# Full GNN transformer layer in raw Bass: a software-pipelined attention block with float32r hi/lo operand pairs, then a feed-forward and layer-norm block

A Trainium2 kernel in raw Bass, reviewed for correctness before it was run.

## The reference

~~~python
import numpy as np
import jax
import jax.numpy as jnp
def _softmax(x, axis=-1):
    return jax.nn.softmax(x, axis=axis)
def _gelu(x):
    return jax.nn.gelu(x, approximate=True)
def _silu(x):
    return jax.nn.silu(x)
def _sigmoid(x):
    return jax.nn.sigmoid(x)
def _layernorm(x, axis=-1, eps=1e-05):
    m = jnp.mean(x, axis=axis, keepdims=True)
    v = jnp.var(x, axis=axis, keepdims=True)
    return (x - m) / jnp.sqrt(v + eps)
def _scatter_add(tgt, idx, src, axis=0):
    return tgt.at[idx].add(src)
def _segment_sum(src, seg, n):
    return jax.ops.segment_sum(src, seg, n)
kernel_name = 'mk_adj_resnorm_d1_adj_r2_02197a'
def setup_inputs(seed: int=0):
    np.random.seed(seed)
    _w = jnp.asarray
    def _rec_inputs():
        import jax
        import jax.numpy as jnp
        _gk = jax.random.key(seed)
        x = -0.0001538 + 1 * jax.random.normal(jax.random.fold_in(_gk, 1), (16, 512, 384), jnp.float32)
        _w = (1.0 + jnp.arange(512, dtype=jnp.float32)) ** (-0.5)
        _w = _w / _w.mean()
        _pij = jnp.clip(0.0078125 * _w[:, None] * _w[None, :], 0.0, 1.0)
        _a = jax.random.uniform(jax.random.fold_in(_gk, 2), (16, 512, 512)) < _pij
        _a = jnp.logical_or(_a, jnp.swapaxes(_a, -1, -2))
        _a = jnp.logical_or(_a, jnp.eye(512, dtype=bool))
        _af = _a.astype(jnp.float32)
        _af = _af * jax.random.uniform(jax.random.fold_in(_gk, 3), (16, 512, 512), jnp.float32, 0.05, 5.06092)
        adj = _af
        return (x, adj)
    x, adj = _rec_inputs()
    def _L0_gnn_setup():
        import jax, jax.numpy as jnp
        import numpy as np
        D_MODEL = 384
        NHEADS = 8
        D_FF = 1536
        B, N = (8, 512)
        EPS = 1e-06
        def _rmsnorm(x, alpha, gamma):
            x = x * jax.lax.rsqrt(jnp.mean(x * x, axis=-1, keepdims=True) + EPS)
            return alpha * x + gamma
        key = jax.random.key(seed)
        ks = jax.random.split(key, 10)
        d, f = (D_MODEL, D_FF)
        s = 1.0 / np.sqrt(d)
        inp = {'x': jax.random.normal(ks[0], (B, N, d), dtype=jnp.float32), 'attn_bias': jax.random.normal(ks[1], (B, N, N), dtype=jnp.float32), 'wq': jax.random.normal(ks[2], (d, d), dtype=jnp.float32) * s, 'bq': jnp.zeros((d,), jnp.float32), 'wk': jax.random.normal(ks[3], (d, d), dtype=jnp.float32) * s, 'bk': jnp.zeros((d,), jnp.float32), 'wv': jax.random.normal(ks[4], (d, d), dtype=jnp.float32) * s, 'bv': jnp.zeros((d,), jnp.float32), 'wo': jax.random.normal(ks[5], (d, d), dtype=jnp.float32) * s, 'bo': jnp.zeros((d,), jnp.float32), 'w1': jax.random.normal(ks[6], (d, f), dtype=jnp.float32) * s, 'b1': jnp.zeros((f,), jnp.float32), 'w2': jax.random.normal(ks[7], (f, d), dtype=jnp.float32) * (1.0 / np.sqrt(f)), 'b2': jnp.zeros((d,), jnp.float32), 'alpha1': jnp.ones((d,), jnp.float32), 'gamma1': jnp.ones((d,), jnp.float32), 'alpha2': jnp.ones((d,), jnp.float32), 'gamma2': jnp.ones((d,), jnp.float32)}
        return inp
    _L0_gnn_all = _L0_gnn_setup()
    _L0_gnn_in = {k: v for k, v in _L0_gnn_all.items() if k in ('wq', 'bq', 'wk', 'bk', 'wv', 'bv', 'wo', 'bo', 'w1', 'b1', 'w2', 'b2', 'alpha1', 'gamma1', 'alpha2', 'gamma2')}
    del _L0_gnn_all
    return {'x': x, 'adj': adj, 'L0_gnn_wq': _L0_gnn_in['wq'], 'L0_gnn_bq': _L0_gnn_in['bq'], 'L0_gnn_wk': _L0_gnn_in['wk'], 'L0_gnn_bk': _L0_gnn_in['bk'], 'L0_gnn_wv': _L0_gnn_in['wv'], 'L0_gnn_bv': _L0_gnn_in['bv'], 'L0_gnn_wo': _L0_gnn_in['wo'], 'L0_gnn_bo': _L0_gnn_in['bo'], 'L0_gnn_w1': _L0_gnn_in['w1'], 'L0_gnn_b1': _L0_gnn_in['b1'], 'L0_gnn_w2': _L0_gnn_in['w2'], 'L0_gnn_b2': _L0_gnn_in['b2'], 'L0_gnn_alpha1': _L0_gnn_in['alpha1'], 'L0_gnn_gamma1': _L0_gnn_in['gamma1'], 'L0_gnn_alpha2': _L0_gnn_in['alpha2'], 'L0_gnn_gamma2': _L0_gnn_in['gamma2']}
def reference(x, adj, L0_gnn_wq, L0_gnn_bq, L0_gnn_wk, L0_gnn_bk, L0_gnn_wv, L0_gnn_bv, L0_gnn_wo, L0_gnn_bo, L0_gnn_w1, L0_gnn_b1, L0_gnn_w2, L0_gnn_b2, L0_gnn_alpha1, L0_gnn_gamma1, L0_gnn_alpha2, L0_gnn_gamma2):
    import jax
    import jax.numpy as jnp
    def _L0_gnn_ref(x, attn_bias, wq, bq, wk, bk, wv, bv, wo, bo, w1, b1, w2, b2, alpha1, gamma1, alpha2, gamma2):
        import jax, jax.numpy as jnp
        import numpy as np
        D_MODEL = 384
        NHEADS = 8
        D_FF = 1536
        B, N = (8, 512)
        EPS = 1e-06
        def _rmsnorm(x, alpha, gamma):
            x = x * jax.lax.rsqrt(jnp.mean(x * x, axis=-1, keepdims=True) + EPS)
            return alpha * x + gamma
        b, n, d = x.shape
        h = NHEADS
        dh = d // h
        scaling = dh ** (-0.5)
        def split_heads(t):
            return t.reshape(b, n, h, dh).transpose(0, 2, 1, 3)
        q = split_heads(x @ wq + bq)
        k = split_heads(x @ wk + bk)
        v = split_heads(x @ wv + bv)
        scores = jnp.einsum('bhqd,bhkd->bhqk', q, k) * scaling
        scores = scores + attn_bias[:, None, :, :]
        attn = jax.nn.softmax(scores, axis=-1)
        ctx = jnp.einsum('bhij,bhjd->bhid', attn, v)
        ctx = ctx.transpose(0, 2, 1, 3).reshape(b, n, d)
        attn_out = ctx @ wo + bo
        x = _rmsnorm(x + attn_out, alpha1, gamma1)
        ff = jax.nn.silu(x @ w1 + b1) @ w2 + b2
        x = _rmsnorm(x + ff, alpha2, gamma2)
        return x
    x = _layernorm(x + _L0_gnn_ref(x, adj, L0_gnn_wq, L0_gnn_bq, L0_gnn_wk, L0_gnn_bk, L0_gnn_wv, L0_gnn_bv, L0_gnn_wo, L0_gnn_bo, L0_gnn_w1, L0_gnn_b1, L0_gnn_w2, L0_gnn_b2, L0_gnn_alpha1, L0_gnn_gamma1, L0_gnn_alpha2, L0_gnn_gamma2), axis=-1)
    return x
_drawn_inputs = setup_inputs
def setup_inputs(seed=0):
    import zlib
    import numpy as np
    out = dict(_drawn_inputs(seed))
    spreads = {'L0_gnn_bq': (0.0, 0.8),
     'L0_gnn_bk': (0.0, 0.8),
     'L0_gnn_bv': (0.0, 0.1),
     'L0_gnn_bo': (0.0, 0.1),
     'L0_gnn_b1': (0.0, 0.341),
     'L0_gnn_b2': (0.0, 0.1),
     'L0_gnn_alpha1': (1.0, 0.2),
     'L0_gnn_gamma1': (1.0, 0.2),
     'L0_gnn_alpha2': (1.0, 0.2),
     'L0_gnn_gamma2': (1.0, 0.2)}
    factors = {}
    for name, (base, spread) in spreads.items():
        noise = np.random.default_rng([zlib.crc32(name.encode()), seed]).standard_normal(out[name].shape)
        drawn = base * np.exp(spread * noise) if base else spread * noise
        out[name] = jnp.asarray(drawn.astype(out[name].dtype))
    for name, factor in factors.items():
        out[name] = (out[name] * factor).astype(out[name].dtype)
    return out
~~~

## The kernel

A first version; none has passed the check yet.

The kernel computes the layer in two blocks that hand over through `h_after_attention` in DRAM. Attention runs 32 score steps per batch. The previous batch's output projection and the next batch's transposes and Q/K projections are slotted into the same steps through the `FILL` table. Projections, scores and feed-forward products use float32r operands split into a rounded part and a residual, to keep near-fp32 accuracy. Within each block, ordering is by monotonic semaphores, with a prologue turn, a register loop over the middle batches, and drain turns.

~~~python
import concourse.bass as bass
from concourse import mybir
from contextlib import ExitStack
F32 = mybir.dt.float32
F32R = mybir.dt.float32r
ALU = mybir.AluOpType
ACT = mybir.ActivationFunctionType
P = 128
B, N, D, H = 16, 512, 384, 8
DH = D // H
FF = 1536
PAIRS = H // 2
QT = N // P
KC = N // P
DC = D // P
FC = FF // P
HALF = 64
SCALE = float(DH) ** -0.5
RMS_EPS = 1e-6
LN_EPS = 1e-5
BIG = 3.0e38
STEPS = H * QT
PAIR_STEPS = 2 * QT
LAG_T = 9
LAG_V = 12
CTX_AT = 19
FILL = [(5, "V", 0), (7, "V", 1), (9, "V", 2), (11, "V", 3), (13, "W", 0), (14, "W", 1), (15, "X", 0), (16, "W", 2),
        (17, "W", 3), (18, "X", 1), (19, "X", 2), (21, "Q", 0), (23, "K", 0), (25, "Q", 1), (26, "K", 1),
        (28, "Q", 2), (30, "K", 2)]
AT = {(kind, i): s for s, kind, i in FILL}
def pieces(c):
    out, at = [], c * P
    while at < (c + 1) * P:
        h, r = divmod(at, DH)
        rows = min(DH - r, (c + 1) * P - at)
        out.append((h, at - c * P, r, rows))
        at += rows
    return out
STACKS = [2 * len(pieces(c)) for c in range(DC)]
def stacked(b, chunks):
    return 16 * (sum(STACKS) * b + sum(STACKS[:chunks]))
def wait_alone(eng, semaphore, count, passed):
    eng.wait_ge(semaphore, count)
    eng.wait_ge(passed, 1)
def attention(nc, x, adj, wq, bq, wk, bk, wv, bv, wo, bo, alpha1, gamma1, h_dram):
    with ExitStack() as ctx:
        def sb(name, shape, dt=F32):
            return ctx.enter_context(nc.sbuf_tensor(name, shape, dt))
        def ps(name):
            return ctx.enter_context(nc.psum_tensor(name, [P, N], F32))
        def sem(name):
            return ctx.enter_context(nc.semaphore(name))
        ident = sb("ident", [P, P])
        wqh, wql = sb("wqh", [P, DC, D], F32R), sb("wql", [P, DC, D], F32R)
        wkh, wkl = sb("wkh", [P, DC, D], F32R), sb("wkl", [P, DC, D], F32R)
        wvh, wvl = sb("wvh", [P, DC, D], F32R), sb("wvl", [P, DC, D], F32R)
        woh, wol = sb("woh", [P, PAIRS, D], F32R), sb("wol", [P, PAIRS, D], F32R)
        bqs, bks = sb("bqs", [P, DC]), sb("bks", [P, DC])
        bvp = sb("bvp", [P, PAIRS])
        bo_b, alpha_b, gamma_b = sb("bo_b", [P, D]), sb("alpha_b", [P, D]), sb("gamma_b", [P, D])
        x_in = sb("x_in", [P, QT, D])
        x_res = sb("x_res", [P, QT, D])
        xTh, xTl = sb("xTh", [P, DC, N], F32R), sb("xTl", [P, DC, N], F32R)
        q_stage = sb("q_stage", [P, 2, N], F32R)
        k_stage = sb("k_stage", [P, 2, N], F32R)
        q_st = sb("q_st", [2 * DH, H, N], F32R)
        k_st = sb("k_st", [2 * DH, H, 2, N], F32R)
        values = sb("values", [P, KC, D + HALF - DH])
        bias = sb("bias", [P, QT, N])
        probs = sb("probs", [P, 2, PAIR_STEPS, N])
        probsT = sb("probsT", [P, 2, 2, N])
        ctxh, ctxl = sb("ctxh", [P, PAIRS, N], F32R), sb("ctxl", [P, PAIRS, N], F32R)
        res = sb("res", [P, 2, D])
        squares = sb("squares", [P, D])
        h_out = sb("h_out", [P, QT, D])
        neg_max, row_sum, row_inv = sb("neg_max", [P, 16]), sb("row_sum", [P, 16]), sb("row_inv", [P, 16])
        sq_sum, mean_sq, rstd = sb("sq_sum", [P, QT]), sb("mean_sq", [P, QT]), sb("rstd", [P, QT])
        minus_half = sb("minus_half", [P, 1])
        score_ps = [ps(f"score_ps{i}") for i in range(2)]
        probsT_ps = [ps(f"probsT_ps{i}") for i in range(2)]
        ctx_ps = [ps(f"ctx_ps{i}") for i in range(2)]
        fill_ps = [ps(f"fill_ps{i}") for i in range(2)]
        zeroed, ident_ready = sem("zeroed"), sem("ident_ready")
        weights_loaded, consts_loaded = sem("weights_loaded"), sem("consts_loaded")
        weights_hi, weights_lo, bq_scaled = sem("weights_hi"), sem("weights_lo"), sem("bq_scaled")
        x_loaded, x_res_loaded = sem("x_loaded"), sem("x_res_loaded")
        bias_loaded = [sem(f"bias_loaded{i}") for i in range(QT)]
        xT_done, xT_hi, xT_lo = sem("xT_done"), sem("xT_hi"), sem("xT_lo")
        qk_done, qk_hi, qk_lo = sem("qk_done"), sem("qk_hi"), sem("qk_lo")
        q_stacked, k_stacked = sem("q_stacked"), sem("k_stacked")
        v_done, v_ready = sem("v_done"), sem("v_ready")
        scores_ready, scores_read = sem("scores_ready"), sem("scores_read")
        exp_done, inv_ready, probs_ready = sem("exp_done"), sem("inv_ready"), sem("probs_ready")
        probsT_done = sem("probsT_done")
        probsT_ready = [sem("probsT_ready0"), sem("probsT_ready1")]
        ctx_done, ctx_hi, ctx_lo = sem("ctx_done"), sem("ctx_hi"), sem("ctx_lo")
        wo_done, res_biased, res_ready, squared = sem("wo_done"), sem("res_biased"), sem("res_ready"), sem("squared")
        mean_ready, rstd_ready, scaled = sem("mean_ready"), sem("rstd_ready"), sem("scaled")
        h_ready, h_stored = sem("h_ready"), sem("h_stored")
        raw = probs[:, :, :, :].rearrange("p a t n -> p (a t n)")
        raw_w = [raw[:, i * DC * D:(i + 1) * DC * D].rearrange("p (c n) -> p c n", c=DC) for i in range(3)]
        raw_wo = raw[:, 3 * DC * D:(3 * DC + PAIRS) * D].rearrange("p (c n) -> p c n", c=PAIRS)
        SPLITS = [(raw_w[0], wqh, wql, SCALE), (raw_w[1], wkh, wkl, 1.0), (raw_w[2], wvh, wvl, 1.0), (raw_wo, woh, wol, 1.0)]
        N_WEIGHT_DMAS, N_CONST_DMAS = 5, 7
        def rows(a, b):
            return a[bass.ds(b, 1)].rearrange("o (t p) n -> p (o t) n", p=P)
        def turns(eng, turn):
            turn(-1, False, False, True)
            turn(0, False, True, True)
            with eng.Fori(1, B - 1) as b:
                turn(b, True, True, True)
            turn(B - 1, True, True, False)
            turn(B, True, False, False)
        def present(kind, prev, cur, nxt):
            return {"V": cur, "W": prev, "X": nxt, "Q": nxt, "K": nxt}[kind]
        def read_out(kind, i, b):
            return {"V": (v_ready, 4 * b + i + 1), "W": (res_ready, 4 * (b - 1) + i + 1), "X": (xT_lo, 3 * (b + 1) + i + 1),
                    "Q": (qk_lo, 6 * (b + 1) + 2 * i + 1), "K": (qk_lo, 6 * (b + 1) + 2 * i + 2)}[kind]
        def wait_bank(eng, j, b, prev, cur, nxt):
            for k in range(j - 2, -1, -2):
                if present(FILL[k][1], prev, cur, nxt):
                    return eng.wait_ge(*read_out(FILL[k][1], FILL[k][2], b))
            if prev or cur:
                if cur:
                    kind = "K" if j % 2 == 0 else "Q"
                    return eng.wait_ge(*read_out(kind, 2, b - 1))
                last = [f for f in range(len(FILL)) if f % 2 == j % 2 and FILL[f][1] in "VW"][-1]
                return eng.wait_ge(*read_out(FILL[last][1], FILL[last][2], b - 1))
        block = ctx.enter_context(nc.Block())
        @block.sync
        def _(sp):
            for i, w in enumerate((wq, wk, wv)):
                sp.dma_start(raw_w[i], w.rearrange("(c p) n -> p c n", p=P)).then_inc(weights_loaded, 16)
            sp.dma_start(x_in[:], rows(x, 0)).then_inc(x_loaded, 16)
            sp.wait_ge(zeroed, 4)
            wo_v = wo.rearrange("(g h r) n -> h r g n", g=PAIRS, h=2)
            bv_v = bv.rearrange("(g h r) -> h r g", g=PAIRS, h=2)
            for h in range(2):
                sp.dma_start(raw_wo[HALF * h:HALF * h + DH], wo_v[h]).then_inc(weights_loaded, 16)
                sp.dma_start(bvp[HALF * h:HALF * h + DH, :], bv_v[h], allow_slow_non_contiguous=True).then_inc(consts_loaded, 16)
            sp.dma_start(bqs[:], bq.rearrange("(c p) -> p c", p=P), allow_slow_non_contiguous=True).then_inc(consts_loaded, 16)
            sp.dma_start(bks[:], bk.rearrange("(c p) -> p c", p=P), allow_slow_non_contiguous=True).then_inc(consts_loaded, 16)
            for dst, src in ((bo_b, bo), (alpha_b, alpha1), (gamma_b, gamma1)):
                sp.dma_start(dst[:], src.rearrange("(o n) -> o n", o=1).broadcast_to([P, D])).then_inc(consts_loaded, 16)
            for qt in range(QT):
                sp.dma_start(bias[:, qt, :], adj[0, qt * P:(qt + 1) * P, :]).then_inc(bias_loaded[qt], 16)
            def stack(b, c, which):
                first = isinstance(b, int) and b == 0
                sp.wait_ge(qk_lo, 6 * b + 2 * c + (1 if which == "q" else 2))
                if not first:
                    sp.wait_ge(scores_ready, STEPS * (b - 1) + PAIR_STEPS * (c + 2))
                for h, at, r, n in pieces(c):
                    if which == "q":
                        for part in range(2):
                            sp.dma_start(q_st[part * DH + r:part * DH + r + n, h, :].bitcast(F32), q_stage[at:at + n, part, :].bitcast(F32))\
                              .then_inc(q_stacked, 16)
                    else:
                        for copy in range(2):
                            sp.dma_start(k_st[copy * DH + r:copy * DH + r + n, h, :, :].bitcast(F32), k_stage[at:at + n, :, :].bitcast(F32))\
                              .then_inc(k_stacked, 16)
            def store(b, tt):
                sp.wait_ge(h_ready, QT * b + tt + 1)
                sp.dma_start(rows(h_dram, b)[:, tt, :], h_out[:, tt, :]).then_inc(h_stored, 16)
            def prev_stores(b, tts):
                for tt in tts:
                    store(b - 1, tt)
            def run(b, prev, cur, nxt):
                if nxt and cur:
                    sp.wait_ge(xT_done, DC * (b + 1))
                    sp.dma_start(x_in[:], rows(x, b + 1)).then_inc(x_loaded, 16)
                if prev:
                    prev_stores(b, (0, 1))
                if prev and cur:
                    prev_stores(b, (2,))
                    sp.wait_ge(res_ready, QT * b)
                if cur:
                    sp.dma_start(x_res[:], rows(x, b)).then_inc(x_res_loaded, 16)
                if prev:
                    prev_stores(b, (3,) if cur else (2, 3))
                if nxt:
                    stack(b + 1, 0, "q")
                    stack(b + 1, 0, "k")
                    stack(b + 1, 1, "q")
                for qt in range(QT):
                    if nxt and cur:
                        sp.wait_ge(scores_read, STEPS * b + STEPS - PAIR_STEPS + 2 * qt + 2)
                        sp.dma_start(bias[:, qt, :], adj[bass.ds(b + 1, 1), qt * P:(qt + 1) * P, :]
                                     .rearrange("o p n -> (o p) n")).then_inc(bias_loaded[qt], 16)
                    if qt == 0 and nxt:
                        stack(b + 1, 1, "k")
                if nxt:
                    stack(b + 1, 2, "q")
                    stack(b + 1, 2, "k")
            turns(sp, run)
            sp.wait_ge(h_stored, 16 * QT * B)
        @block.gpsimd
        def _(pool):
            pool.memset(ident[:], 0.0).then_inc(zeroed, 1)
            pool.memset(raw_wo, 0.0).then_inc(zeroed, 1)
            pool.memset(bvp[:], 0.0).then_inc(zeroed, 1)
            pool.memset(minus_half[:], -0.5).then_inc(zeroed, 1)
            pool.wait_ge(zeroed, 4)
            pool.affine_select(out=ident[:], in_=ident[:], compare_op=ALU.not_equal, fill=1.0, base=0,
                               pattern=[[-1, P]], channel_multiplier=1).then_inc(ident_ready, 1)
            pool.memset(values[:, :, D:], 0.0).then_inc(ident_ready, 1)
            pool.wait_ge(consts_loaded, 16 * N_CONST_DMAS)
            def run(b, prev, cur, nxt):
                for s in range(STEPS):
                    g = STEPS * b + s
                    if (cur and (s > 0 or prev)) or (prev and s == 0):
                        tile = (s - 1) % STEPS
                        slot, t = tile // PAIR_STEPS % 2, tile % PAIR_STEPS
                        wait_alone(pool, inv_ready, g, zeroed)
                        pool.tensor_scalar(probs[:, slot, t, :], probs[:, slot, t, :],
                                           row_inv[:, slot * PAIR_STEPS + t:slot * PAIR_STEPS + t + 1], 1.0,
                                           ALU.mult, ALU.mult).then_inc(probs_ready, 1)
                    if not prev:
                        continue
                    for tt in range(QT):
                        if s == 4 + 2 * tt:
                            if tt == 0:
                                pool.wait_ge(x_res_loaded, 16 * b)
                            pool.tensor_tensor(x_res[:, tt, :], x_res[:, tt, :], bo_b[:], ALU.add).then_inc(res_biased, 1)
                        if s == AT["W", tt] + 2:
                            wait_alone(pool, squared, QT * (b - 1) + tt + 1, zeroed)
                            pool.tensor_scalar(mean_sq[:, tt:tt + 1], sq_sum[:, tt:tt + 1], 1.0 / D, RMS_EPS,
                                               ALU.mult, ALU.add).then_inc(mean_ready, 1)
                            pool.wait_ge(mean_ready, QT * (b - 1) + tt + 1)
                            pool.tensor_tensor(rstd[:, tt:tt + 1], mean_sq[:, tt:tt + 1], minus_half[:], ALU.pow)\
                                .then_inc(rstd_ready, 1)
                        if s == AT["W", tt] + 4:
                            pool.wait_ge(scaled, QT * (b - 1) + tt + 1)
                            pool.tensor_tensor(h_out[:, tt, :], h_out[:, tt, :], gamma_b[:], ALU.add).then_inc(h_ready, 1)
            turns(pool, run)
        @block.scalar
        def _(act):
            for i, (w, hi, lo, scale) in enumerate(SPLITS):
                act.wait_ge(weights_loaded, 16 * N_WEIGHT_DMAS)
                act.activation(hi[:], w, ACT.Copy, scale=scale).then_inc(weights_hi, 1)
            act.wait_ge(bq_scaled, 1)
            def run(b, prev, cur, nxt):
                for s in range(STEPS):
                    g = STEPS * b + s
                    if cur:
                        slot, t = s // PAIR_STEPS % 2, s % PAIR_STEPS
                        col = slot * PAIR_STEPS + t
                        act.wait_ge(scores_read, g + 1)
                        act.activation(probs[:, slot, t, :], probs[:, slot, t, :], ACT.Exp, bias=neg_max[:, col:col + 1],
                                       scale=-1.0, accum_out=row_sum[:, col:col + 1]).then_inc(exp_done, 1)
                    if s % 2 == LAG_T % 2 and ((cur and s >= LAG_T) or (prev and s < LAG_T)):
                        m0 = (s - LAG_T) // 2
                        act.wait_ge(probsT_done, g - LAG_T + 1)
                        if prev or m0 >= 2:
                            act.wait_ge(ctx_done, KC * PAIRS * b + m0 - 1)
                        act.activation(probsT[:, m0 % 2, 0, :], probsT_ps[0][:], ACT.Copy).then_inc(probsT_ready[0], 1)
                    for at, kind, i in FILL:
                        if s != (at + 1) % STEPS or not present(kind, prev, cur, nxt):
                            continue
                        bank = fill_ps[[f[1:] for f in FILL].index((kind, i)) % 2]
                        if kind == "V":
                            act.wait_ge(v_done, KC * b + i + 1)
                            if prev:
                                act.wait_ge(ctx_done, KC * PAIRS * b - KC + i + 1)
                            act.activation(values[:, i, 0:D], bank[:, 0:D], ACT.Copy).then_inc(v_ready, 1)
                        if kind == "X":
                            act.wait_ge(xT_done, DC * (b + 1) + i + 1)
                            act.activation(xTh[:, i, :], bank[:], ACT.Copy).then_inc(xT_hi, 1)
                        if kind in "QK":
                            stage, col, done = (q_stage, bqs, q_stacked) if kind == "Q" else (k_stage, bks, k_stacked)
                            act.wait_ge(qk_done, 6 * (b + 1) + 2 * i + (1 if kind == "Q" else 2))
                            if i > 0 or cur:
                                act.wait_ge(done, stacked(b + 1, i))
                            act.activation(stage[:, 0, :], bank[:], ACT.Identity, bias=col[:, i:i + 1]).then_inc(qk_hi, 1)
                    for tt in range(QT):
                        if prev and s == AT["W", tt] + 2:
                            act.wait_ge(res_ready, QT * (b - 1) + tt + 1)
                            act.activation(squares[:], res[:, tt % 2, :], ACT.Square, accum_out=sq_sum[:, tt:tt + 1])\
                               .then_inc(squared, 1)
                    if s % PAIR_STEPS == CTX_AT % PAIR_STEPS and ((cur and s >= CTX_AT) or (prev and s < CTX_AT)):
                        g0 = (s - CTX_AT) // PAIR_STEPS
                        act.wait_ge(ctx_done, KC * (PAIRS * b + g0 + 1))
                        if prev and g0 >= 0:
                            act.wait_ge(wo_done, QT * b)
                        act.activation(ctxh[:, g0 % PAIRS, :], ctx_ps[g0 % 2][:], ACT.Identity,
                                       bias=bvp[:, g0 % PAIRS:g0 % PAIRS + 1]).then_inc(ctx_hi, 1)
            turns(act, run)
        @block.vector
        def _(dve):
            dve.wait_ge(consts_loaded, 16 * N_CONST_DMAS)
            dve.tensor_scalar(bqs[:], bqs[:], SCALE, None, ALU.mult).then_inc(bq_scaled, 1)
            for i, (w, hi, lo, scale) in enumerate(SPLITS):
                dve.wait_ge(weights_hi, i + 1)
                dve.scalar_tensor_tensor(lo[:], w, scale, hi[:].bitcast(F32), ALU.mult, ALU.subtract).then_inc(weights_lo, 1)
            dve.wait_ge(bq_scaled, 1)
            dve.wait_ge(weights_lo, len(SPLITS))
            def run(b, prev, cur, nxt):
                for s in range(STEPS):
                    g = STEPS * b + s
                    slot, t = s // PAIR_STEPS % 2, s % PAIR_STEPS
                    if cur:
                        if s < PAIR_STEPS and s % 2 == 0:
                            dve.wait_ge(bias_loaded[t // 2], 16 * (b + 1))
                        dve.wait_ge(scores_ready, g + 1)
                        if prev or s >= 2 * PAIR_STEPS:
                            dve.wait_ge(probsT_done, g - t - PAIR_STEPS - (1 if t % 2 == 0 else 0))
                        dve.wait_ge(zeroed, 1)
                        col = slot * PAIR_STEPS + t
                        dve.tensor_tensor_reduce(out=probs[:, slot, t, :], in0=score_ps[s % 2][:], in1=bias[:, t // 2, :],
                                                 scale=-1.0, scalar=BIG, op0=ALU.add, op1=ALU.min,
                                                 accum_out=neg_max[:, col:col + 1]).then_inc(scores_read, 1)
                    if (cur and (s > 0 or prev)) or (prev and s == 0):
                        tile = (s - 1) % STEPS
                        col = tile % (2 * PAIR_STEPS)
                        dve.wait_ge(exp_done, g)
                        if not (isinstance(b, int) and b == 0 and s <= 2 * PAIR_STEPS):
                            dve.wait_ge(probs_ready, g - 2 * PAIR_STEPS)
                        dve.reciprocal(row_inv[:, col:col + 1], row_sum[:, col:col + 1]).then_inc(inv_ready, 1)
                    if s % 2 != LAG_T % 2 and ((cur and s >= LAG_T) or (prev and s < LAG_T)):
                        m0 = (s - LAG_T) // 2
                        dve.wait_ge(probsT_done, g - LAG_T + 1)
                        if prev or m0 >= 2:
                            dve.wait_ge(ctx_done, KC * PAIRS * b + m0 - 1)
                        dve.tensor_copy(probsT[:, m0 % 2, 1, :], probsT_ps[1][:]).then_inc(probsT_ready[1], 1)
                    for tt in range(QT):
                        if prev and s == AT["W", tt] + 1:
                            bank = fill_ps[[f[1:] for f in FILL].index(("W", tt)) % 2]
                            dve.wait_ge(wo_done, QT * (b - 1) + tt + 1)
                            dve.wait_ge(res_biased, QT * (b - 1) + tt + 1)
                            if tt >= 2:
                                dve.wait_ge(scaled, QT * (b - 1) + tt - 1)
                            dve.tensor_tensor(res[:, tt % 2, :], bank[:, 0:D], x_res[:, tt, :], ALU.add).then_inc(res_ready, 1)
                        if prev and s == AT["W", tt] + 3:
                            dve.wait_ge(rstd_ready, QT * (b - 1) + tt + 1)
                            if not (isinstance(b, int) and b == 1) and tt == 0:
                                wait_stored(dve, b)
                            dve.scalar_tensor_tensor(h_out[:, tt, :], res[:, tt % 2, :], rstd[:, tt:tt + 1], alpha_b[:],
                                                     ALU.mult, ALU.mult).then_inc(scaled, 1)
                    for at, kind, i in FILL:
                        if s != (at + 1) % STEPS or not present(kind, prev, cur, nxt):
                            continue
                        bank = fill_ps[[f[1:] for f in FILL].index((kind, i)) % 2]
                        if kind == "X":
                            dve.wait_ge(xT_hi, DC * (b + 1) + i + 1)
                            dve.tensor_tensor(xTl[:, i, :], bank[:], xTh[:, i, :].bitcast(F32), ALU.subtract).then_inc(xT_lo, 1)
                        if kind in "QK":
                            stage, col = (q_stage, bqs) if kind == "Q" else (k_stage, bks)
                            dve.wait_ge(qk_hi, 6 * (b + 1) + 2 * i + (1 if kind == "Q" else 2))
                            dve.scalar_tensor_tensor(stage[:, 1, :], bank[:], col[:, i:i + 1], stage[:, 0, :].bitcast(F32),
                                                     ALU.add, ALU.subtract).then_inc(qk_lo, 1)
                    if s % PAIR_STEPS == CTX_AT % PAIR_STEPS and ((cur and s >= CTX_AT) or (prev and s < CTX_AT)):
                        g0 = (s - CTX_AT) // PAIR_STEPS
                        dve.wait_ge(ctx_hi, PAIRS * b + g0 + 1)
                        dve.scalar_tensor_tensor(ctxl[:, g0 % PAIRS, :], ctx_ps[g0 % 2][:], bvp[:, g0 % PAIRS:g0 % PAIRS + 1],
                                                 ctxh[:, g0 % PAIRS, :].bitcast(F32), ALU.add, ALU.subtract).then_inc(ctx_lo, 1)
            def wait_stored(eng, b):
                eng.wait_ge(h_stored, 16 * QT * (b - 1))
            turns(dve, run)
        @block.tensor
        def _(pe):
            pe.wait_ge(ident_ready, 2)
            pe.wait_ge(weights_lo, len(SPLITS))
            def product(out, terms):
                for k, (a, b) in enumerate(terms):
                    last = pe.matmul(out, a, b, start=(k == 0), stop=(k == len(terms) - 1))
                return last
            def fill(kind, i, b, bank):
                if kind == "X":
                    if i == 0:
                        pe.wait_ge(x_loaded, 16 * (b + 2))
                    for tt in range(QT):
                        last = pe.transpose(bank[:, tt * P:(tt + 1) * P], x_in[:, tt, i * P:(i + 1) * P], ident[:])
                    last.then_inc(xT_done, 1)
                elif kind in "QK":
                    if i == 0 and kind == "Q":
                        pe.wait_ge(xT_lo, DC * (b + 2))
                    wh, wl = (wqh, wql) if kind == "Q" else (wkh, wkl)
                    cols = slice(i * P, (i + 1) * P)
                    product(bank[:], [t for c in range(DC) for t in ((wh[:, c, cols], xTh[:, c, :]), (wh[:, c, cols], xTl[:, c, :]),
                                                                     (wl[:, c, cols], xTh[:, c, :]))]).then_inc(qk_done, 1)
                elif kind == "V":
                    cols = slice(i * P, (i + 1) * P)
                    product(bank[:, 0:D], [t for c in range(DC) for t in (
                        (xTh[:, c, cols], wvh[:, c, :]), (xTh[:, c, cols], wvl[:, c, :]),
                        (xTl[:, c, cols], wvh[:, c, :]))]).then_inc(v_done, 1)
                else:
                    if i == 0:
                        pe.wait_ge(ctx_lo, PAIRS * b)
                    cols = slice(i * P, (i + 1) * P)
                    product(bank[:, 0:D], [t for c in range(PAIRS) for t in (
                        (ctxh[:, c, cols], woh[:, c, :]), (ctxh[:, c, cols], wol[:, c, :]),
                        (ctxl[:, c, cols], woh[:, c, :]))]).then_inc(wo_done, 1)
            def run(b, prev, cur, nxt):
                for s in range(STEPS):
                    g = STEPS * b + s
                    if cur:
                        pair, t = s // PAIR_STEPS, s % PAIR_STEPS
                        h, qt = 2 * pair + t % 2, t // 2
                        if t == 0:
                            pe.wait_ge(q_stacked, stacked(b, min(pair + 1, DC)))
                            pe.wait_ge(k_stacked, stacked(b, min(pair + 1, DC)))
                        if prev or s >= 2:
                            pe.wait_ge(scores_read, g - 1)
                        product(score_ps[s % 2][:], [(q_st[:, h, qt * P:(qt + 1) * P], k_st[:, h, part, :])
                                                     for part in range(2)]).then_inc(scores_ready, 1)
                    if (cur and s >= LAG_T) or (prev and s < LAG_T):
                        n0 = s - LAG_T
                        g0, t = n0 // PAIR_STEPS, n0 % PAIR_STEPS
                        kc, h = t // 2, t % 2
                        pe.wait_ge(probs_ready, STEPS * b + PAIR_STEPS * g0 + PAIR_STEPS - 1 + h)
                        if prev or n0 >= 2:
                            pe.wait_ge(probsT_ready[h], (STEPS // 2) * b + n0 // 2)
                        for qt in range(QT):
                            last = pe.transpose(probsT_ps[h][:, qt * P:(qt + 1) * P],
                                                probs[:, g0 % 2, 2 * qt + h, kc * P:(kc + 1) * P], ident[:])
                        last.then_inc(probsT_done, 1)
                    if s % 2 == LAG_V % 2 and ((cur and s >= LAG_V) or (prev and s < LAG_V)):
                        m0 = (s - LAG_V) // 2
                        g0, kc = m0 // KC, m0 % KC
                        for h in range(2):
                            pe.wait_ge(probsT_ready[h], (STEPS // 2) * b + m0 + 1)
                        if g0 == 0:
                            pe.wait_ge(v_ready, KC * b + kc + 1)
                        if kc == 0 and (prev or g0 >= 2):
                            pe.wait_ge(ctx_lo, PAIRS * b + g0 - 1)
                        for h in range(2):
                            head = 2 * (g0 % PAIRS) + h
                            last = pe.matmul(ctx_ps[g0 % 2][HALF * h:HALF * (h + 1), :], values[:, kc, head * DH:head * DH + HALF],
                                             probsT[:, kc % 2, h, :], start=(kc == 0), stop=(kc == KC - 1))
                        last.then_inc(ctx_done, 1)
                    for j, (at, kind, i) in enumerate(FILL):
                        if at == s and present(kind, prev, cur, nxt):
                            wait_bank(pe, j, b, prev, cur, nxt)
                            fill(kind, i, b, fill_ps[j % 2])
            turns(pe, run)
def feed_forward(nc, h_dram, x, w1, b1, w2, b2, alpha2, gamma2, out):
    with ExitStack() as ctx:
        def sb(name, shape, dt=F32):
            return ctx.enter_context(nc.sbuf_tensor(name, shape, dt))
        def ps(name):
            return ctx.enter_context(nc.psum_tensor(name, [P, N], F32))
        def sem(name):
            return ctx.enter_context(nc.semaphore(name))
        RAW = 4
        ident = sb("f_ident", [P, P])
        w1h, w1l = sb("w1h", [P, DC, FF], F32R), sb("w1l", [P, DC, FF], F32R)
        w2h, w2l = sb("w2h", [P, FC, D], F32R), sb("w2l", [P, FC, D], F32R)
        raw = sb("raw", [P, RAW, FF])
        b1c = sb("b1c", [P, FC])
        b2_b, alpha_b, gamma_b = sb("b2_b", [P, D]), sb("alpha2_b", [P, D]), sb("gamma2_b", [P, D])
        h_in = sb("h_in", [P, QT, D])
        h_res = sb("h_res", [P, QT, D])
        x_res = sb("f_x_res", [P, QT, D])
        hTh, hTl = sb("hTh", [P, DC, N], F32R), sb("hTl", [P, DC, N], F32R)
        act_f = sb("act_f", [P, 2, N])
        acth, actl = sb("acth", [P, FC, N], F32R), sb("actl", [P, FC, N], F32R)
        res = sb("f_res", [P, 2, D])
        squares = sb("f_squares", [P, D])
        y = sb("y", [P, 2, D])
        o = sb("o", [P, 2, D])
        sq_sum, mean_sq, rstd = sb("f_sq_sum", [P, QT]), sb("f_mean_sq", [P, QT]), sb("f_rstd", [P, QT])
        stats, mean_var = sb("stats", [P, QT, 6]), sb("mean_var", [P, QT, 2])
        var_eps, rstd2 = sb("var_eps", [P, QT]), sb("rstd2", [P, QT])
        minus_half = sb("f_minus_half", [P, 1])
        up_ps = [ps(f"up_ps{i}") for i in range(3)]
        down_ps = [ps(f"down_ps{i}") for i in range(2)]
        hT_ps = [ps(f"hT_ps{i}") for i in range(2)]
        zeroed, ident_ready, consts_loaded = sem("f_zeroed"), sem("f_ident_ready"), sem("f_consts_loaded")
        raw_loaded = [sem(f"raw_loaded{i}") for i in range(RAW)]
        w_hi, w_lo = sem("w_hi"), sem("w_lo")
        h_loaded, x_loaded = sem("h_loaded"), sem("f_x_loaded")
        hT_done, hT_hi, hT_lo = sem("hT_done"), sem("hT_hi"), sem("hT_lo")
        up_done, silu_done, act_hi, act_lo = sem("up_done"), sem("silu_done"), sem("act_hi"), sem("act_lo")
        down_done, res_biased, x_biased = sem("down_done"), sem("f_res_biased"), sem("x_biased")
        res_ready, squared, mean_ready, rstd_ready = sem("f_res_ready"), sem("f_squared"), sem("f_mean_ready"), sem("f_rstd_ready")
        scaled, y_ready, stats_ready, mv_ready = sem("f_scaled"), sem("y_ready"), sem("stats_ready"), sem("mv_ready")
        var_ready, rstd2_ready, o_ready = sem("var_ready"), sem("rstd2_ready"), sem("o_ready")
        o_stored = [sem("o_stored0"), sem("o_stored1")]
        w1_v = w1.rearrange("(c p) n -> p c n", p=P)
        w2_v = w2.rearrange("(f p) n -> p f n", p=P)
        per = FF // D
        PIECES = [(w1_v[:, c, :], w1h[:, c, :], w1l[:, c, :]) for c in range(DC)] + \
                 [(w2_v[:, per * i:per * (i + 1), :], w2h[:, per * i:per * (i + 1), :].rearrange("p f n -> p (f n)"),
                   w2l[:, per * i:per * (i + 1), :].rearrange("p f n -> p (f n)")) for i in range(FC // per)]
        def rows(a, b):
            return a[bass.ds(b, 1)].rearrange("o (t p) n -> p (o t) n", p=P)
        def turns(eng, turn):
            turn(0, True, False)
            with eng.Fori(1, B - 1) as b:
                turn(b, False, False)
            turn(B - 1, False, True)
        block = ctx.enter_context(nc.Block())
        @block.sync
        def _(sp):
            sp.dma_start(h_in[:], rows(h_dram, 0)).then_inc(h_loaded, 16)
            for i, (src, _, _) in enumerate(PIECES):
                if i >= RAW:
                    sp.wait_ge(w_lo, i - RAW + 1)
                dst = raw[:, i % RAW, :]
                if i >= DC:
                    dst = dst.rearrange("p (f n) -> p f n", n=D)
                sp.dma_start(dst, src).then_inc(raw_loaded[i % RAW], 16)
                if i == 0:
                    sp.dma_start(b1c[:], b1.rearrange("(f p) -> p f", p=P), allow_slow_non_contiguous=True).then_inc(consts_loaded, 16)
                    for dst, src in ((b2_b, b2), (alpha_b, alpha2), (gamma_b, gamma2)):
                        sp.dma_start(dst[:], src.rearrange("(o n) -> o n", o=1).broadcast_to([P, D])).then_inc(consts_loaded, 16)
            def store(b, tt):
                sp.wait_ge(o_ready, QT * b + tt + 1)
                sp.dma_start(rows(out, b)[:, tt, :], o[:, tt % 2, :]).then_inc(o_stored[tt % 2], 16)
            def turn(b, first, last):
                if not first:
                    store(b - 1, 3)
                    sp.wait_ge(y_ready, QT * b)
                sp.dma_start(x_res[:], rows(x, b)).then_inc(x_loaded, 16)
                if not last:
                    sp.wait_ge(hT_done, DC * (b + 1))
                    sp.wait_ge(res_biased, QT * (b + 1))
                    sp.dma_start(h_in[:], rows(h_dram, b + 1)).then_inc(h_loaded, 16)
                for tt in range(3):
                    store(b, tt)
            turns(sp, turn)
            store(B - 1, 3)
            for parity in range(2):
                sp.wait_ge(o_stored[parity], 16 * QT // 2 * B)
        @block.gpsimd
        def _(pool):
            pool.memset(ident[:], 0.0).then_inc(zeroed, 1)
            pool.memset(minus_half[:], -0.5).then_inc(zeroed, 1)
            pool.wait_ge(zeroed, 2)
            pool.affine_select(out=ident[:], in_=ident[:], compare_op=ALU.not_equal, fill=1.0, base=0,
                               pattern=[[-1, P]], channel_multiplier=1).then_inc(ident_ready, 1)
            pool.wait_ge(consts_loaded, 64)
            def rstd_1(b, tt):
                wait_alone(pool, squared, QT * b + tt + 1, zeroed)
                pool.tensor_scalar(mean_sq[:, tt:tt + 1], sq_sum[:, tt:tt + 1], 1.0 / D, RMS_EPS,
                                   ALU.mult, ALU.add).then_inc(mean_ready, 1)
                pool.wait_ge(mean_ready, QT * b + tt + 1)
                pool.tensor_tensor(rstd[:, tt:tt + 1], mean_sq[:, tt:tt + 1], minus_half[:], ALU.pow).then_inc(rstd_ready, 1)
            def rstd_2(b, tt):
                wait_alone(pool, mv_ready, QT * b + tt + 1, zeroed)
                pool.tensor_scalar(var_eps[:, tt:tt + 1], mean_var[:, tt, 1:2], LN_EPS, 1.0, ALU.add, ALU.mult)\
                    .then_inc(var_ready, 1)
                pool.wait_ge(var_ready, QT * b + tt + 1)
                pool.tensor_tensor(rstd2[:, tt:tt + 1], var_eps[:, tt:tt + 1], minus_half[:], ALU.pow).then_inc(rstd2_ready, 1)
            def turn(b, first, last):
                pool.wait_ge(h_loaded, 16 * (b + 1))
                if not first:
                    pool.wait_ge(res_ready, QT * b)
                for tt in range(QT):
                    pool.tensor_tensor(h_res[:, tt, :], h_in[:, tt, :], b2_b[:], ALU.add).then_inc(res_biased, 1)
                pool.wait_ge(x_loaded, 16 * (b + 1))
                for tt in range(QT):
                    pool.tensor_tensor(x_res[:, tt, :], x_res[:, tt, :], gamma_b[:], ALU.add).then_inc(x_biased, 1)
                for tt in range(QT):
                    rstd_1(b, tt)
                    rstd_2(b, tt)
            turns(pool, turn)
        @block.scalar
        def _(act):
            for i, (_, hi, _) in enumerate(PIECES):
                act.wait_ge(raw_loaded[i % RAW], 16 * (i // RAW + 1))
                act.activation(hi, raw[:, i % RAW, :], ACT.Copy).then_inc(w_hi, 1)
            def transposed(b, c):
                act.wait_ge(hT_done, DC * b + c + 1)
                act.activation(hTh[:, c, :], hT_ps[c % 2][:], ACT.Copy).then_inc(hT_hi, 1)
            for c in range(DC):
                transposed(0, c)
            act.wait_ge(consts_loaded, 64)
            def turn(b, first, last):
                for f in range(FC):
                    act.wait_ge(up_done, FC * b + f + 1)
                    if not first or f >= 2:
                        act.wait_ge(act_lo, FC * b + f - 1)
                    act.activation(act_f[:, f % 2, :], up_ps[f % 3][:], ACT.Silu, bias=b1c[:, f:f + 1]).then_inc(silu_done, 1)
                for tt in range(QT):
                    act.wait_ge(res_ready, QT * b + tt + 1)
                    act.activation(squares[:], res[:, tt % 2, :], ACT.Square, accum_out=sq_sum[:, tt:tt + 1]).then_inc(squared, 1)
                    if not last and tt < DC:
                        transposed(b + 1, tt)
            turns(act, turn)
        @block.vector
        def _(dve):
            for i, (_, hi, lo) in enumerate(PIECES):
                dve.wait_ge(w_hi, i + 1)
                dve.tensor_tensor(lo, raw[:, i % RAW, :], hi.bitcast(F32), ALU.subtract).then_inc(w_lo, 1)
            def transposed(b, c):
                dve.wait_ge(hT_hi, DC * b + c + 1)
                dve.tensor_tensor(hTl[:, c, :], hT_ps[c % 2][:], hTh[:, c, :].bitcast(F32), ALU.subtract).then_inc(hT_lo, 1)
            for c in range(DC):
                transposed(0, c)
            dve.wait_ge(consts_loaded, 64)
            def add_residual(b, tt):
                dve.wait_ge(down_done, QT * b + tt + 1)
                dve.wait_ge(res_biased, QT * b + tt + 1)
                dve.tensor_tensor(res[:, tt % 2, :], down_ps[tt % 2][:, 0:D], h_res[:, tt, :], ALU.add).then_inc(res_ready, 1)
            def finish(b, tt, first):
                dve.wait_ge(rstd_ready, QT * b + tt + 1)
                dve.scalar_tensor_tensor(y[:, tt % 2, :], res[:, tt % 2, :], rstd[:, tt:tt + 1], alpha_b[:],
                                         ALU.mult, ALU.mult).then_inc(scaled, 1)
                dve.wait_ge(scaled, QT * b + tt + 1)
                dve.wait_ge(x_biased, QT * b + tt + 1)
                dve.tensor_tensor(y[:, tt % 2, :], y[:, tt % 2, :], x_res[:, tt, :], ALU.add).then_inc(y_ready, 1)
                dve.wait_ge(y_ready, QT * b + tt + 1)
                dve.bn_stats(stats[:, tt, :], y[:, tt % 2, :]).then_inc(stats_ready, 1)
                wait_alone(dve, stats_ready, QT * b + tt + 1, zeroed)
                dve.bn_aggr(mean_var[:, tt, :], stats[:, tt, :]).then_inc(mv_ready, 1)
                dve.wait_ge(rstd2_ready, QT * b + tt + 1)
                if not first or tt >= 2:
                    dve.wait_ge(o_stored[tt % 2], 16 * ((QT // 2) * b + tt // 2))
                dve.tensor_scalar(o[:, tt % 2, :], y[:, tt % 2, :], mean_var[:, tt, 0:1], rstd2[:, tt:tt + 1],
                                  ALU.subtract, ALU.mult).then_inc(o_ready, 1)
            def turn(b, first, last):
                for f in range(FC):
                    dve.wait_ge(silu_done, FC * b + f + 1)
                    if not first and f == 0:
                        dve.wait_ge(down_done, QT * b)
                    dve.tensor_copy(acth[:, f, :], act_f[:, f % 2, :]).then_inc(act_hi, 1)
                    dve.wait_ge(act_hi, FC * b + f + 1)
                    dve.tensor_tensor(actl[:, f, :], act_f[:, f % 2, :], acth[:, f, :].bitcast(F32), ALU.subtract).then_inc(act_lo, 1)
                for tt in range(QT):
                    add_residual(b, tt)
                    if not last and tt < DC:
                        transposed(b + 1, tt)
                    finish(b, tt, first)
            turns(dve, turn)
        @block.tensor
        def _(pe):
            pe.wait_ge(ident_ready, 1)
            def product(out, terms):
                for k, (a, b) in enumerate(terms):
                    last = pe.matmul(out, a, b, start=(k == 0), stop=(k == len(terms) - 1))
                return last
            def transpose(b, c, first):
                if c == 0:
                    pe.wait_ge(h_loaded, 16 * (b + 1))
                if not first or c >= 2:
                    pe.wait_ge(hT_lo, DC * b + c - 1)
                for tt in range(QT):
                    last = pe.transpose(hT_ps[c % 2][:, tt * P:(tt + 1) * P], h_in[:, tt, c * P:(c + 1) * P], ident[:])
                last.then_inc(hT_done, 1)
            for c in range(DC):
                transpose(0, c, True)
            pe.wait_ge(w_lo, len(PIECES))
            def turn(b, first, last):
                pe.wait_ge(hT_lo, DC * (b + 1))
                for f in range(FC):
                    cols = slice(f * P, (f + 1) * P)
                    if not first or f >= 3:
                        pe.wait_ge(silu_done, FC * b + f - 2)
                    product(up_ps[f % 3][:], [t for c in range(DC) for t in (
                        (w1h[:, c, cols], hTh[:, c, :]), (w1h[:, c, cols], hTl[:, c, :]),
                        (w1l[:, c, cols], hTh[:, c, :]))]).then_inc(up_done, 1)
                for tt in range(QT):
                    cols = slice(tt * P, (tt + 1) * P)
                    if not first or tt >= 2:
                        pe.wait_ge(res_ready, QT * b + tt - 1)
                    for f in range(FC):
                        if tt == 0:
                            pe.wait_ge(act_lo, FC * b + f + 1)
                        for k, (a, w) in enumerate(((acth, w2h), (acth, w2l), (actl, w2h))):
                            mm = pe.matmul(down_ps[tt % 2][:, 0:D], a[:, f, cols], w[:, f, :], start=(f == 0 and k == 0),
                                           stop=(f == FC - 1 and k == 2))
                    mm.then_inc(down_done, 1)
                    if not last and tt < DC:
                        transpose(b + 1, tt, False)
            turns(pe, turn)
def gnn_layer(nc, x, adj, wq, bq, wk, bk, wv, bv, wo, bo, w1, b1, w2, b2, alpha1, gamma1, alpha2, gamma2, out):
    h_dram = nc.dram_tensor("h_after_attention", (B, N, D), F32).ap()
    attention(nc, x, adj, wq, bq, wk, bk, wv, bv, wo, bo, alpha1, gamma1, h_dram)
    feed_forward(nc, h_dram, x, w1, b1, w2, b2, alpha2, gamma2, out)
_WEIGHTS = ["wq", "bq", "wk", "bk", "wv", "bv", "wo", "bo", "w1", "b1", "w2", "b2", "alpha1", "gamma1", "alpha2", "gamma2"]
_INS = ["x", "adj"] + [f"L0_gnn_{w}" for w in _WEIGHTS]
def kernel(**inputs):
    import numpy as _np
    import concourse.bacc as _bacc
    from concourse import mybir as _mybir
    from concourse.bass_utils import run_bass_kernel_spmd as _run
    nc = _bacc.Bacc("TRN2", target_bir_lowering=False, num_devices=1)
    arrays, args = {}, []
    for name in _INS:
        a = _np.ascontiguousarray(inputs[name])
        arrays[f"in_{name}_dram"] = a
        args.append(nc.dram_tensor(f"in_{name}_dram", a.shape, _mybir.dt.from_np(a.dtype), kind="ExternalInput").ap())
    args.append(nc.dram_tensor("out_0_dram", (B, N, D), F32, kind="ExternalOutput").ap())
    gnn_layer(nc, *args)
    r = _run(nc, [arrays], core_ids=[0])
    return r.results[0]["out_0_dram"]
~~~

## The check

The check is the build for the chip, then a run in the instruction-level simulator with its race detector on. The run must end, and the outputs must be finite and agree with the reference within bounds. The ways it can end:

A. it passes
B. a data race: two accesses to the same memory (SBUF, PSUM or DRAM) that nothing orders, a PSUM bank conflict among them
C. a semaphore race: a wait that different increments can meet, or an increment or clear that is not ordered with a wait and can change what the wait sees
D. deadlock or hang: instructions wait on each other for ever, whether the build finds the cycle, the simulator stops, or the run times out
E. NaN or inf turns up in an output or on the way
F. wrong values: finite, but they differ from the reference by more than the check allows
G. a read of memory that was never written or still holds another tile's data, or an access out of bounds
H. the build refuses the kernel: no space, an operand or instruction that the hardware rules do not allow, or a check of the builder such as low-precision accumulation
I. the chip stops the program with an error

## The review, before the run

**Space.** Attention's SBUF tensors sum to about 209,950 bytes per partition. The Trainium skill's SBUF page gives roughly 208 KiB (212,992) usable, so it fits with about 3 KB to spare. Feed-forward needs about 198 KB. PSUM use is 8 banks, then 7.

**Scores.** PE waits `scores_read >= g - 1` before reusing `score_ps[s % 2]`, which is exactly the read of step g-2. The stacked operands give (qh+ql)(kh+kl). Rows 0–95 of `q_st` and `k_st` are fully written. `pieces` gives 3, 4 and 3 pieces, so `STACKS` is [6, 8, 6].

**Restaging.** ACT waits `stacked(b + 1, i)` before refilling a stage. Chunk c+1's DMAs therefore start only after chunk c's have all landed, and no wait can be met by a mixture. Overwriting `q_st`/`k_st` waits `PAIR_STEPS * (c + 2)` score steps, which covers heads 0–2, 2–5 and 5–7.

**probs slots.** Rewriting a slot in pair G needs pair G-2's transposes: 8(G-2)+7 for even t, 8(G-2)+8 for odd t. `g - t - PAIR_STEPS - (1 if t % 2 == 0 else 0)` gives those numbers. `neg_max`, `row_sum` and `row_inv` reuse follows from the same chain. The raw weights borrowed in `probs` are finished before step 0 (`weights_lo`).

**probsT, ctx, values.** Negative `m0` and `g0` in a `prev` turn map correctly: s=0 gives n0=-9, which is transpose 23 of the previous batch. `ctx_done >= KC * PAIRS * b + m0 - 1` frees the buffer used by m0-2. V fills land at ACT steps 6, 8, 10, 12, each after the previous batch's last reads at PE steps 4, 6, 8, 10. The two heads in one `ctx_ps` bank lie in different quadrants, so two `start` flags are safe by the zero-region rule on the skill's PSUM page.

**fill banks.** Every `wait_bank` case was walked. Turn -1 starts empty, V0 waits `qk_lo` 6b+6, and turn 16 waits `res_ready` 60. No circular wait was found: W0 at PE 13 leads to DVE 14, ACT 15, Pool 15, then DVE 16.

**DMA buffers.** `x_in` waits `xT_done`, `x_res` waits `res_ready`, and `bias` waits pair 3's reads. `h_out` waits `h_stored`, with no newer store possible at that point. Final counts are 1024 for `h_stored` and 512 per `o_stored`.

**Feed-forward.** `transpose(b, 0)` waits only `3b - 1`, while its bank was last used by (b-1, 2). The wait `hT_lo >= DC * (b + 1)` at the start of the enclosing turn already covers that. `up_ps`, `act_f`, `down_ps`, `o` and `raw` all have exact distances. Besides work from before its turn, SP's h prefetch depends only on Pool's first adds, so it cannot lock.

**Same-engine order.** Read-after-write pairs carry waits: `mean_ready`, `scaled`, `y_ready`, `stats_ready`, `act_hi`. ACT rewrites `squares` at steps 15 and 16 with only its FIFO order between them. Nothing reads that buffer, and the writes are in order.

**Values.** Zeroed `raw_wo` and `bvp` rows cancel the 16 surplus context rows. The tail columns of `values` are zeroed for head 7. The bias of V is added after softmax, whose rows sum to one. The scale is applied to both wq and bq. RMS and layer norm match the reference.

**Least trust.** Builder rules around `q_st[...].bitcast(F32)` come first. A plain float32 DMA produces an operand that a float32r matmul consumes. The bits are already rounded, and the bitcast avoids the cast that the skill's DMA page reserves for GpSimd, but a verifier could still object to the producer. Smaller doubts are `"o p n -> (o p) n"` on a sliced row block (o has size 1), register-valued waits fused into `tensor_scalar`, and `ALU.pow` on Pool.

Chances: A 52%, B 9%, C 4%, D 5%, E 2%, F 6%, G 2%, H 18%, I 2%.

Forecast: A

## The result

The version failed with a data race.

~~~text
RaceCondition: Single-core race (core 0)
WRITE(squares) without proper synchronization with prior op WRITE(squares) which is Activation instruction #103, but this WRITE is only synchronized with Activation instructions through #100.
Prior Instruction I-1172 : ACT Activation wait:S[res_ready]>=R[Activation_tmp_1169] out=[dt.float32@squares_set:[[384, 128], [1, 384]], dt.float32@sq_sum_set:[[4, 128], [1, 1]]] in=[dt.float32@res_set:[[768, 128], [1, 384]], 0, 1, 0] func=ActivationFunctionType.Square  update:S[squared]++1
Current Instruction I-1188 : ACT Activation wait:S[res_ready]>=R[Activation_tmp_1185] out=[dt.float32@squares_set:[[384, 128], [1, 384]], dt.float32@sq_sum_set+1:[[4, 128], [1, 1]]] in=[dt.float32@res_set+384:[[768, 128], [1, 384]], 0, 1, 0] func=ActivationFunctionType.Square  update:S[squared]++1
~~~

## The repair

A later version passed the same check. Against the failing version:

~~~diff
--- before.py
+++ after.py
@@ -40,8 +40,10 @@
 def stacked(b, chunks):
     return 16 * (sum(STACKS) * b + sum(STACKS[:chunks]))
 def wait_alone(eng, semaphore, count, passed):
+    if not isinstance(count, int):
+        eng.lower_val(count)
+    eng.wait_ge(passed, 1)
     eng.wait_ge(semaphore, count)
-    eng.wait_ge(passed, 1)
 def attention(nc, x, adj, wq, bq, wk, bk, wv, bv, wo, bo, alpha1, gamma1, h_dram):
     with ExitStack() as ctx:
         def sb(name, shape, dt=F32):
@@ -146,7 +148,7 @@
                 sp.dma_start(bias[:, qt, :], adj[0, qt * P:(qt + 1) * P, :]).then_inc(bias_loaded[qt], 16)
             def stack(b, c, which):
                 first = isinstance(b, int) and b == 0
-                sp.wait_ge(qk_lo, 6 * b + 2 * c + (1 if which == "q" else 2))
+                wait_alone(sp, qk_lo, 6 * b + 2 * c + (1 if which == "q" else 2), zeroed)
                 if not first:
                     sp.wait_ge(scores_ready, STEPS * (b - 1) + PAIR_STEPS * (c + 2))
                 for h, at, r, n in pieces(c):
@@ -192,7 +194,7 @@
                     stack(b + 1, 2, "q")
                     stack(b + 1, 2, "k")
             turns(sp, run)
-            sp.wait_ge(h_stored, 16 * QT * B)
+            sp.wait_ge(h_stored, 16 * (QT * B + 1))
         @block.gpsimd
         def _(pool):
             pool.memset(ident[:], 0.0).then_inc(zeroed, 1)
@@ -203,6 +205,7 @@
             pool.affine_select(out=ident[:], in_=ident[:], compare_op=ALU.not_equal, fill=1.0, base=0,
                                pattern=[[-1, P]], channel_multiplier=1).then_inc(ident_ready, 1)
             pool.memset(values[:, :, D:], 0.0).then_inc(ident_ready, 1)
+            pool.memset(h_out[:, 0, 0:1], 0.0).then_inc(h_stored, 16)
             pool.wait_ge(consts_loaded, 16 * N_CONST_DMAS)
             def run(b, prev, cur, nxt):
                 for s in range(STEPS):
@@ -274,6 +277,8 @@
                     for tt in range(QT):
                         if prev and s == AT["W", tt] + 2:
                             act.wait_ge(res_ready, QT * (b - 1) + tt + 1)
+                            if tt > 0:
+                                act.wait_ge(squared, QT * (b - 1) + tt)
                             act.activation(squares[:], res[:, tt % 2, :], ACT.Square, accum_out=sq_sum[:, tt:tt + 1])\
                                .then_inc(squared, 1)
                     if s % PAIR_STEPS == CTX_AT % PAIR_STEPS and ((cur and s >= CTX_AT) or (prev and s < CTX_AT)):
@@ -300,10 +305,9 @@
                     if cur:
                         if s < PAIR_STEPS and s % 2 == 0:
                             dve.wait_ge(bias_loaded[t // 2], 16 * (b + 1))
-                        dve.wait_ge(scores_ready, g + 1)
                         if prev or s >= 2 * PAIR_STEPS:
                             dve.wait_ge(probsT_done, g - t - PAIR_STEPS - (1 if t % 2 == 0 else 0))
-                        dve.wait_ge(zeroed, 1)
+                        wait_alone(dve, scores_ready, g + 1, zeroed)
                         col = slot * PAIR_STEPS + t
                         dve.tensor_tensor_reduce(out=probs[:, slot, t, :], in0=score_ps[s % 2][:], in1=bias[:, t // 2, :],
                                                  scale=-1.0, scalar=BIG, op0=ALU.add, op1=ALU.min,
@@ -331,8 +335,8 @@
                             dve.tensor_tensor(res[:, tt % 2, :], bank[:, 0:D], x_res[:, tt, :], ALU.add).then_inc(res_ready, 1)
                         if prev and s == AT["W", tt] + 3:
                             dve.wait_ge(rstd_ready, QT * (b - 1) + tt + 1)
-                            if not (isinstance(b, int) and b == 1) and tt == 0:
-                                wait_stored(dve, b)
+                            if tt == 0:
+                                dve.wait_ge(h_stored, 16 * (QT * (b - 1) + 1))
                             dve.scalar_tensor_tensor(h_out[:, tt, :], res[:, tt % 2, :], rstd[:, tt:tt + 1], alpha_b[:],
                                                      ALU.mult, ALU.mult).then_inc(scaled, 1)
                     for at, kind, i in FILL:
@@ -352,8 +356,6 @@
                         dve.wait_ge(ctx_hi, PAIRS * b + g0 + 1)
                         dve.scalar_tensor_tensor(ctxl[:, g0 % PAIRS, :], ctx_ps[g0 % 2][:], bvp[:, g0 % PAIRS:g0 % PAIRS + 1],
                                                  ctxh[:, g0 % PAIRS, :].bitcast(F32), ALU.add, ALU.subtract).then_inc(ctx_lo, 1)
-            def wait_stored(eng, b):
-                eng.wait_ge(h_stored, 16 * QT * (b - 1))
             turns(dve, run)
         @block.tensor
         def _(pe):
@@ -512,7 +514,7 @@
                     sp.wait_ge(y_ready, QT * b)
                 sp.dma_start(x_res[:], rows(x, b)).then_inc(x_loaded, 16)
                 if not last:
-                    sp.wait_ge(hT_done, DC * (b + 1))
+                    wait_alone(sp, hT_done, DC * (b + 1), zeroed)
                     sp.wait_ge(res_biased, QT * (b + 1))
                     sp.dma_start(h_in[:], rows(h_dram, b + 1)).then_inc(h_loaded, 16)
                 for tt in range(3):
@@ -573,6 +575,8 @@
                     act.activation(act_f[:, f % 2, :], up_ps[f % 3][:], ACT.Silu, bias=b1c[:, f:f + 1]).then_inc(silu_done, 1)
                 for tt in range(QT):
                     act.wait_ge(res_ready, QT * b + tt + 1)
+                    if tt > 0:
+                        act.wait_ge(squared, QT * b + tt)
                     act.activation(squares[:], res[:, tt % 2, :], ACT.Square, accum_out=sq_sum[:, tt:tt + 1]).then_inc(squared, 1)
                     if not last and tt < DC:
                         transposed(b + 1, tt)
~~~

## Which parts matter

Each of these was run through the same check:

- the repair without its part at lines 43 to 44 (from `eng.wait_ge(semaphore, count)`) of the failing version: passed the check
- the repair without its part at lines 303 to 306 (from `dve.wait_ge(scores_ready, g + 1)`) of the failing version: passed the check
- the repair without its part at lines 515 to 576 (from `sp.wait_ge(hT_done, DC * (b + 1))`) of the failing version: passed the check
- only the part of the repair at lines 206 to 277 (from `pool.wait_ge(consts_loaded, 16 * N_CONST_DMAS)`) of the failing version: failed with a data race ("RaceCondition: Single-core race (core 0) / WRITE(h_out) without proper synchronization with prior op READ(h_out) that updates h_stored to 976, but this WRITE only waited on h_stored >= 960. The prior op is SDMA packets on HWDGE queue of SP (qSPDynamicHW) engines 0,1,2,3,4,5,6,7,8,9,10,11,12,13,14,15 (#807 on engine 0). / Prior Instruction I-353 :  SP DMACopy wait:S[h_ready]>=60 out=[dt.float32@h_after_attention_set+2899968:[[384, 128], [1, 384]]] in=[dt.float32@h_out_set+1152:[[1536, 128], [1, 384]]] queue=qSPDynamicHW mode=Copy oob_is_err=True cce_op=Al")
- the repair without its part at lines 149 to 195 (from `sp.wait_ge(qk_lo, 6 * b + 2 * c + (1 if which == "q" else 2))`) of the failing version: failed with a semaphore race ("SemaphoreRace: SP (I-4466) waits for semaphore $142 h_stored >= 1024, which can be met by SP (I-355) (incremented it to 992), SP (I-357) (incremented it to 1008), SP (I-359) (incremented it to 1024) and also by SP (I-357) (incremented it to 1008), SP (I-359) (incremented it to 1024), SP (I-361) (incremented it to 1040): on hardware the wait may pass after either.")
- the repair without its part at lines 334 to 356 (from `if not (isinstance(b, int) and b == 1) and tt == 0:`) of the failing version: failed with a data race ("RaceCondition: Single-core race (core 0) / WRITE(h_out) without proper synchronization with prior op READ(h_out) that updates h_stored to 976, but this WRITE only waited on h_stored >= 960. The prior op is SDMA packets on HWDGE queue of SP (qSPDynamicHW) engines 0,1,2,3,4,5,6,7,8,9,10,11,12,13,14,15 (#807 on engine 0). / Prior Instruction I-371 :  SP DMACopy wait:S[h_ready]>=60 out=[dt.float32@h_after_attention_set+2899968:[[384, 128], [1, 384]]] in=[dt.float32@h_out_set+1152:[[1536, 128], [1, 384]]] queue=qSPDynamicHW mode=Copy oob_is_err=True cce_op=Al")

## Why

**The fault.** In attention's scalar program, all four residual tiles send their elementwise squares to one scratch tile: `act.activation(squares[:], res[:, tt % 2, :], ACT.Square, accum_out=sq_sum[:, tt:tt + 1])`. Only the row sums are wanted. Before each write, ACT waits only on `res_ready`, and no wait there names the previous write of `squares`.

The printed numbers can be counted out.
- ACT issues 4 activations for `SPLITS`, 9 in turn -1 and 59 in turn 0: 32 exps, 12 `probsT` copies, 4 V, 9 X/Q/K and 2 ctx. That makes 72.
- In the turn with b = 1, up to and including the Square of tt = 0 at step 15, it issues 16 exps, 8 copies, 4 V, 2 ctx and that Square. That makes 31, so this Square is #103.
- #102 is the copy of step 15, #101 its exp and #100 the exp of step 14.
- The Square of tt = 1 comes at step 16, after that step's exp and `xTh` copy. The operands `sq_sum_set` and `sq_sum_set+1` confirm the pair.

At step 16, ACT has heard of its own completions only through other engines. Its exp waits for the DVE's step-16 `scores_read`, and its Square waits for a `res_ready` raised in DVE step 15. By then the DVE has passed `dve.wait_ge(exp_done, g)` for step 15, which proves the exp of step 14 (#100) and nothing later.

The path from #103 runs through `squared`, then Pool's `rstd_ready`, then the DVE's scaling of tt = 0. That scaling is in DVE step 16, after that step's `scores_read`, so the news comes too late for this Square.

By the same reading, tt = 3 against tt = 2 (steps 19 and 18) was also open. tt = 2 (step 18) was already ordered after tt = 1 (step 16), because the DVE waits `rstd_ready` for tt = 1 before it adds tt = 2.

**The repair.** The cure is the pair `if tt > 0:` and `act.wait_ge(squared, QT * (b - 1) + tt)` in attention. After tile tt-1, `squared` stands at exactly that value, so the earlier Square has completed before the next is issued. This is a real ordering, not a silenced check. tt = 0 needs no wait: the DVE passes `rstd_ready` for the previous batch's tt = 3 before it raises the new `res_ready`.

**The rest.**
- The `wait_alone` rewrite, the DVE reordering around `scores_ready`, and the feed-forward part (its SP wait and its `squared` wait) are each not needed while the others stay. The repair passed without each of them, taken one at a time. In feed-forward, `finish(b, tt, first)` already waits `rstd_ready` before the next `res_ready`.
- The three `h_stored` edits belong together. The new memset adds 16, so the old DVE wait, 960 at b = 16, falls one store short of 976. The old final wait of 1024 is then passed on the way to 1040. The three failing part runs print exactly these numbers. They come from keeping the seed without its matching waits and are not faults of the original counts.

**Not settled.** No run has the attention `squared` wait without the seed, so whether the seed is needed is not run. One reason one might suspect: b = 1 is always a loop trip, so the guard `isinstance(b, int) and b == 1` never holds, and that trip waits for `h_stored` >= 0. The two part runs that kept the old DVE wait, with the seed in place, went past that trip without a report and stopped only at b = 16. The run without lines 149 to 195 also drops the `wait_alone` in `stack`, but its failure concerns only the final `h_stored` wait.

## On a chip

Probably harmless to the result: no instruction in the code reads `squares`, and each Square puts its row sum in its own column of `sq_sum`, so the order of the two scratch writes cannot reach the output. The Trainium skill's "PSUM — Partial Sum Buffer" page also calls the ScalarE queue strict FIFO. This rests on the code and that page; no run on a chip is shown.

## The review in hindsight

The review found the exact place and then closed it wrongly: "ACT rewrites `squares` at steps 15 and 16 with only its FIFO order between them. Nothing reads that buffer, and the writes are in order." It assumed that issue order on one engine counts as ordering, and that a tile without readers cannot race. The check stated was for "two accesses to the same memory", and two writes are enough.

The code gave a warning. Dependent pairs on one engine carry explicit waits, for example `pool.wait_ge(mean_ready, QT * (b - 1) + tt + 1)` right after the instruction that raises it. The review listed such waits for read-after-write and did not ask the same of write-after-write.

Following the semaphores for this one pair would have settled it. The `res_ready` of tt = 1 comes from DVE step 15, whose newest knowledge of ACT is the exp of step 14, while the first Square is in ACT step 15.

The counts the review gave for `h_stored` agree with the failing part runs once the seed's 16 is taken off. Its least-trusted place, the float32r bitcasts, was not where the run stopped.

## What to carry to other kernels

Treat a throwaway output, such as the elementwise result beside an `accum_out`, as a buffer like any other: this check demanded a semaphore path between two writes of it, even on one engine (ACT here) and with no reader. When consecutive uses of such a tile move to neighbouring pipeline steps, find the newest own instruction the engine has heard back about, and see whether it covers the earlier write. When a semaphore gains a seed increment, shift every wait on it: here each wait left at its old value failed the check. The skill's DMA page asks that a DMA semaphore be dedicated and be 0 at its first DMA use, which this seed of `h_stored` does not keep, so check that before copying it for a chip.
